# A change to a kernel

A Trainium2 kernel in raw Bass. Each change is traced through the code before it is run; then its result is given, and at the end why.

## The inputs

The reference program's inputs, by name, type and shape:

~~~text
x: float32 [3125, 256]
src: int32 [100000]
dst: int32 [100000]
edge_weight: float32 [100000]
L0_gnn_wq: float32 [256, 256]
L0_gnn_bq: float32 [256]
L0_gnn_wk: float32 [256, 256]
L0_gnn_bk: float32 [256]
L0_gnn_wv: float32 [256, 256]
L0_gnn_bv: float32 [256]
L0_gnn_ws: float32 [256, 256]
L0_gnn_bs: float32 [256]
L0_gnn_we: float32 [1, 1]
L0_gnn_be: float32 [1]
L0_gnn_g1: float32 [256]
L0_gnn_b1: float32 [256]
L0_gnn_g2: float32 [256]
L0_gnn_b2: float32 [256]
L0_gnn_w_ff1: float32 [256, 512]
L0_gnn_b_ff1: float32 [512]
L0_gnn_w_ff2: float32 [512, 256]
L0_gnn_b_ff2: float32 [256]
L0_ffn_router_w: float32 [32, 256]
L0_ffn_router_b: float32 [32]
L0_ffn_W1: float32 [32, 256, 64]
L0_ffn_b1: float32 [32, 64]
L0_ffn_W2: float32 [32, 64, 256]
L0_ffn_b2: float32 [32, 256]
~~~

## The kernel

This version passes the check below. Parts that the changes do not touch are left out, as marked.

~~~python
import concourse.bass as bass
from concourse import mybir
from contextlib import ExitStack
F32 = mybir.dt.float32
F32R = mybir.dt.float32r
BF16 = mybir.dt.bfloat16
I32 = mybir.dt.int32
U32 = mybir.dt.uint32
ALU = mybir.AluOpType
ACT = mybir.ActivationFunctionType
AX = mybir.AxisListType.X
N, D, E = 3125, 256, 100000
FF = 2 * D
NEXP, HID = 32, 64
EPS = 1e-5
RSQRT = float(0x5F3759DF)
NEWTON = 3
P = 128
TILE = 125
NT = N // TILE
KH = D // P
CHUNK = 128
SUB = 2
PC = 8
PP = 98
EROW = PC * CHUNK
NC = PP * PC
SPAN = SUB * CHUNK
PS = PC // SUB
NS = PP * PS
WIN = 5
NW = N // WIN
STEPS = -(-E // SPAN) + NW - 1
GROUP = 2
GC = GROUP * SUB
LOADG = 8
BODY = 2 * LOADG
NG = -(-STEPS // (BODY * GROUP)) * BODY
TURNS = NG // BODY
SLOTS = NG * GROUP
SBLK = SLOTS // P
LO = 128
ROW = NT * LO
DIST = 5
TABW = 2 * CHUNK + 3 * CHUNK // 2
BIG = 1e30
MAGIC = 12582912.0
SHIFT = 30.0
SCALE = float(D) ** -0.5
MT = (N + NEXP * (P - 1)) // P
ZROWS = MT * P // (2 * TURNS)
XROW = HID + 1
W_ROW = KH * HID + D + 1
SCH = [(c, min(512, ROW - c)) for c in range(0, ROW, 512)]
TRG = [(g, min(4, NT - g)) for g in range(0, NT, 4)]
class Order:
    def __init__(self, eng, sem, per=None):
        self.eng, self.sem, self.per, self.base, self.n = eng, sem, per, 0, 0
    def begin(self, t):
        self.base, self.n = t * self.per, 0
    def end(self):
        assert self.n == self.per, (self.n, self.per)
    def __call__(self, ins, mark=None):
        ins.then_inc(self.sem, 1)
        self.n += 1
        self.eng.wait_ge(self.sem, self.base + self.n)
        if mark is not None:
            self.eng.sem_inc(mark, 1)
def gnn_moe(nc, x, src, dst, edge_weight, wq, bq, wk, bk, wv, bv, ws, bs, we, be, g1, b1, g2, b2,
            w_ff1, b_ff1, w_ff2, b_ff2, router_w, router_b, W1, eb1, W2, eb2, out):
    ctx = ExitStack()
    with ctx:
        def sb(name, shape, dt=F32):
            return ctx.enter_context(nc.sbuf_tensor(name, shape, dt))
        def sem(name):
            return ctx.enter_context(nc.semaphore(name))
        def sem2(name):
            return [sem(name + "0"), sem(name + "1")]
        edge_tab = nc.dram_tensor("edge_tab", [NC, TABW], F32)
        term_rows = nc.dram_tensor("term_rows", [3, SLOTS * SUB, CHUNK], BF16)
        dist_dram = nc.dram_tensor("dist_dram", [DIST, LO], BF16)
        last_lin = nc.dram_tensor("last_lin", [NW], U32)
        adj = nc.dram_tensor("adj", [SLOTS * WIN, ROW], F32)
        xs_dram = nc.dram_tensor("xs_dram", [MT * P, D], F32)
        ys_dram = nc.dram_tensor("ys_dram", [MT * P, D], F32)
        w_dram = nc.dram_tensor("w_dram", [NEXP * P, W_ROW], F32)
        q_dram = nc.dram_tensor("q_dram", [NT, P, KH * TILE], F32)
# ... lines 88 to 95 left out
        before = sb("before", [P, P])
# ... lines 97 to 114 left out
        with nc.sbuf_tensor("kT", [P, KH, NT, LO], F32) as kT, nc.sbuf_tensor("tables", [P, KH * ROW], F32) as tables:
# ... lines 116 to 120 left out
        V = V_buf[0:TILE, :].rearrange("p (t d) -> p t d", d=D)
        x1 = sb("x1", [TILE, NT, D])
        ARENA = 19050
        arena = sb("arena", [P, ARENA])
        at = [0]
        def view(cols, rows_=P):
            at[0] += cols
            assert at[0] <= ARENA, at[0]
            return arena[0:rows_, at[0] - cols:at[0]]
        step_space = at[0]
        w_e, neg_e = view(EROW, PP), view(EROW + 1, PP)
        F_e, B_e, t_e, dstf = (view(EROW, PP) for _ in range(4))
        di, si = view(EROW, PP).bitcast(I32), view(EROW, PP).bitcast(I32)
        srcf, hi_e, sq_e, sqh_e = F_e, neg_e, w_e, B_e
        edges_only = at[0]
        tab_e = view(PC * TABW, PP).rearrange("p (k c) -> p k c", k=PC)
        codes_o, vals_o = tab_e[:, :, 0:CHUNK], tab_e[:, :, CHUNK:2 * CHUNK]
        terms_o = tab_e[:, :, 2 * CHUNK:TABW].bitcast(BF16).rearrange("p k (c e) -> p k c e", c=3)
        edges_end = at[0]
        gath = arena[:, 0:SBLK * SUB * TABW].rearrange("p (b u c) -> p b u c", b=SBLK, u=SUB)
        assert SBLK * SUB * TABW <= edges_only
        cmp_o = view(4 * P)
        s_row, o_row, iota_c = view(4 * P), view(4 * P), view(4 * P)
        cmp_s, s_row, o_row, iota_c = (v[:, 0:NS] for v in (cmp_o, s_row, o_row, iota_c))
        diag_flat = view(SBLK * P)
        diag = diag_flat.rearrange("p (b e) -> p b e", b=SBLK)
        s_diag = diag_flat[0:PP, 0:NS]
        e_diag = diag_flat[0:PP, NS:NS + 4 * PP]
        diag_c, diag_e = s_diag.rearrange("p (b e) -> p b e", b=PS), e_diag.rearrange("p (b e) -> p b e", b=4)
        c_row = view(SLOTS)
        code_tab, nval_tab = (tables[:, i * SLOTS * SUB:(i + 1) * SLOTS * SUB] for i in range(2))
        keep_tab = tables[:, 2 * SLOTS * SUB:2 * SLOTS * SUB + SLOTS]
        h = view(2 * D, TILE).rearrange("p (s d) -> p s d", s=2)
        hT, qs = (view(2 * KH * TILE).rearrange("p (s k t) -> p s k t", s=2, k=KH) for _ in range(2))
        at[0] = step_space
        STAGES = 4
        Xs = view(STAGES * GC * TILE).rearrange("p (s k m) -> p s k m", s=STAGES, k=GC)
        Ys = view(STAGES * GC * LO).rearrange("p (s k l) -> p s k l", s=STAGES, k=GC)
        stage = view(STAGES * GROUP * LO).rearrange("p (s k l) -> p s k l", s=STAGES, k=GROUP)
        assert at[0] <= SBLK * SUB * TABW
        at[0] = SBLK * SUB * TABW
        LOADW = LOADG * GC * CHUNK
        dist_rows = view(LOADW)[0:DIST, :].bitcast(BF16).rearrange("p (s c) -> p s c", s=2)
        assert at[0] <= edges_end
        at[0] = 0
        A_sb = view(2 * ROW).rearrange("p (s c) -> p s c", s=2)
        Z = view(2 * ROW).rearrange("p (s c) -> p s c", s=2)
        PT = view(2 * NT * TILE).rearrange("p (s j d) -> p s j d", s=2, j=NT)
        at[0] = 0
        def two(*shape):
            n = 2
            for d in shape:
                n *= d
            v = view(n)
            if len(shape) == 1:
                return v.rearrange("p (s c) -> p s c", s=2)
            return v.rearrange("p (s a c) -> p s a c", s=2, a=shape[0])
        gT, x1T, xfT = two(FF // P, TILE), two(KH, TILE), two(KH, TILE)
        x1c, xf = two(D), two(D)
        x_all = view(NT * D, TILE).rearrange("p (t d) -> p t d", d=D)
        xf_all = x_all
        owner = view(MT * NEXP).rearrange("p (j e) -> p j e", e=NEXP)
        RT = NT * NEXP
        k_flat = kT[:, :, :, :].rearrange("p k j l -> p (k j l)")
        lg, work, hot, total, upto, fresh = (k_flat[:, i * RT:(i + 1) * RT] for i in range(6))
        by_tile = lambda ap: ap.rearrange("p (t e) -> p t e", e=NEXP)
        by_exp = lambda ap: ap.rearrange("p (e t) -> p e t", t=NT)
        ES = 8
        xs, ws_e = (V_buf[:, a:a + ES * n].rearrange("p (s c) -> p s c", s=ES) for a, n in ((0, D), (ES * D, W_ROW + 1)))
        xsT, hid, ys = (view(ES * n).rearrange("p (s c) -> p s c", s=ES) for n in (KH * P, P, D))
        best, exp_of, pos = (view(NT, TILE) for _ in range(3))
        pos_i, own_row, oidx = view(NT, TILE).bitcast(U32), view(MT).bitcast(U32), view(ES).bitcast(U32)
        ntile, tincl, tbase, own = view(NEXP), view(NEXP), view(NEXP), view(MT)
        w1s, w2s = ws_e[:, :, 0:KH * HID], ws_e[:, :, KH * HID:W_ROW]
        fcol = sb("fcol", [P, PS])
        guards = sb("guards", [P, 2])
        cnt = sb("cnt", [P, SBLK])
        cidx = sb("cidx", [P, SUB, SBLK], U32)
# ... lines 199 to 205 left out
        qT = wq_sb[:, :, :].rearrange("p k n -> p (k n)")[:, 0:2 * KH * TILE].rearrange("p (s k t) -> p s k t", s=2, k=KH)
        st0 = tables[0:TILE, KH * ROW - 6 * NT:KH * ROW].rearrange("p (t c) -> p t c", c=6)
        assert 2 * SLOTS * SUB + SLOTS + 7 * NT <= KH * ROW
        st1 = wv_sb[0:TILE, 0, 0:6 * NT].rearrange("p (t c) -> p t c", c=6)
        small_at = [0]
        def small(cols):
            small_at[0] += cols
            return wk_sb[0:TILE, 0, small_at[0] - cols:small_at[0]]
# ... lines 214 to 218 left out
        var, dif = sb("var", [TILE, NT]), sb("dif", [TILE, NT])
        nmr = tables[0:TILE, KH * ROW - 7 * NT:KH * ROW - 6 * NT]
        mx, mxr, nmax, den, rden = (small(n) for n in (8, 1, 2, 2, 2))
        has = small(2)
        yt = ws_sb[0:TILE, 0, :]
        bank = [ctx.enter_context(nc.psum_tensor(f"bank{i}", [P, 512], F32)) for i in range(8)]
        XLOADS = 5
# ... lines 226 to 232 left out
        terms_stored = sem("terms_stored")
        code_set, idx_set, rel_set, tabT_done, tab_set, keep_set = (sem(n) for n in (
            "code_set", "idx_set", "rel_set", "tabT_done", "tab_set", "keep_set"))
        gath_in = [sem(f"gath_in{b}") for b in range(SBLK)]
        last_set, last_stored, last_in, arow_set = (sem(n) for n in ("last_set", "last_stored", "last_in", "arow_set"))
# ... lines 238 to 240 left out
        h_ready, hT_ps, hT_ready, kq_ps, vs_ps, k_ready, q_ready, vs_ready = (sem(n) for n in (
            "h_ready", "hT_ps", "hT_ready", "kq_ps", "vs_ps", "k_ready", "q_ready", "vs_ready"))
        q_stored = sem2("q_stored")
# ... lines 244 to 246 left out
        stored = [sem(f"stored{q}") for q in range(STAGES)]
# ... lines 248 to 265 left out
        NWB = NW // TILE
        NCONST = 8
# ... lines 268 to 273 left out
        def node_tile(v, t):
            return v[:, bass.ds(t, 1), :].rearrange("p t d -> p (t d)")
        R_LAG = 7
        KV_FIRST = 5
        def skewed(eng, front, back, pause=None):
            def pair(i):
                front(2 * i + 1, 1, i)
                back(2 * i, 0, i)
                front(2 * i + 2, 0, i + 1)
                back(2 * i + 1, 1, i)
# ... lines 284 to 292 left out
            back(NT - 1, 0, NT // 2)
        def pipeline(eng, *stages, n=NT, per=2):
            most = max(lag for _, lag in stages)
            begin = -(-(most + per + 1) // per)
            end = n // per
            def at_time(i, r):
                for step, lag in stages:
                    c = r - lag
                    if not (isinstance(i, int) and not 0 <= per * i + c < n):
                        step(per * i + c, c % per, i + c // per)
            for t in range(per * begin):
                at_time(t // per, t % per)
            with eng.Fori(begin, end) as i:
                for r in range(per):
                    at_time(i, r)
            for t in range(per * end, n + most):
                at_time(t // per, t % per)
        def staged(norm_, front, back):
            def step(t, s, u, v):
                if not (isinstance(t, int) and t + 1 >= NT):
                    front(t + 1, 1 - s, v)
                if not (isinstance(t, int) and t + 2 >= NT):
                    norm_(t + 2, s, u + 1)
                back(t, s, u)
# ... lines 317 to 322 left out
        def each(eng, step):
            for t in range(3):
                step(t, t % 2, t // 2)
            with eng.Fori(1, NT // 2) as i:
                step(2 * i + 1, 1, i)
                step(2 * i + 2, 0, i + 1)
        def turns(eng, step):
            def turn(i):
                for j in range(BODY):
                    step(i * BODY + j, j, i)
            turn(0)
            with eng.Fori(1, TURNS - 1) as i:
                turn(i)
            turn(TURNS - 1)
        def wait_from(eng, s, value):
            if not (isinstance(value, int) and value <= 0):
                eng.wait_ge(s, value)
        def product_bank(j):
            return bank[j % 2 + 4 * (j % STAGES // 2)]
        def j_bank(first, s):
            return first + s % 2
# ... lines 344 to 364 left out
        def _(sp):
# ... lines 366 to 386 left out
            for b in range(WIN):
                sp.dma_start(arow0[b:TILE:WIN, :], spread, allow_slow_non_contiguous=True).then_inc(last_in, 16)
            sp.wait_ge(code_set, 1)
            sp.wait_ge(val_set, 1)
# ... lines 391 to 397 left out
            def load_rows(n, s):
                sp.dma_start(dist_rows[2:DIST, s, :], term_rows.ap().rearrange("c i e -> c (i e)")[
                    :, bass.ds(n * LOADW, LOADW)]).then_inc(rows_in[s], 16)
# ... lines 401 to 404 left out
            def put(g, j, i):
                if j % LOADG == 0:
                    sp.dma_start(xs_dram.ap()[bass.ds((2 * i + j // LOADG) * ZROWS, ZROWS), :], zeros[0:ZROWS, 0:D]).then_inc(xs_zeroed, 16)
                if j % LOADG == LOADG - 2 and not (isinstance(i, int) and i == TURNS - 1):
                    sp.wait_ge(dist_done, g + 2)
                    load_rows(2 * i + j // LOADG + 2, j // LOADG)
                sp.wait_ge(sums_ready, g + 1)
                sp.dma_start(adj_v[:, bass.ds(g * GROUP, GROUP), :],
                             stage[0:TILE, j % STAGES, :, :]).then_inc(stored[j % STAGES], 16)
            turns(sp, put)
            def load_q(t, s, u):
                wait_from(sp, q_split, t - 1)
                sp.dma_start(qT[:, s, :, :].rearrange("p k t -> p (k t)"),
                             q_v[:, bass.ds(t, 1), :].rearrange("p t c -> p (t c)")).then_inc(q_in[s], 16)
                if isinstance(t, int):
                    for dst_ap, src_ap in w_parts[2 * t:2 * t + 2]:
                        sp.dma_start(dst_ap, src_ap, allow_slow_non_contiguous=True).then_inc(w_made, 16)
            sp.wait_ge(q_stored[0], 16 * (NT // 2 + 1))
            sp.wait_ge(q_stored[1], 16 * (NT // 2))
            each(sp, load_q)
            sp.wait_ge(x1_ready, NT)
# ... lines 426 to 429 left out
            def load_xs(j, s, u):
                wait_from(sp, xsT_ps, j - ES + 1)
                sp.dma_start(xs[:, s, :], node_tile(xs_v, j)).then_inc(xs_in[s], 16)
            def put_ys(j, s, u):
                sp.wait_ge(ys_set, j + 1)
                sp.dma_start(node_tile(ys_v, j), ys[:, s, :]).then_inc(ys_stored[s], 16)
            pipeline(sp, (load_xs, 0), (put_ys, 6), n=MT, per=ES)
            for i in range(XLOADS):
                c = slice(i * NT // XLOADS, (i + 1) * NT // XLOADS)
# ... lines 439 to 442 left out
        def _(pool):
# ... lines 444 to 446 left out
            pool.wait_ge(pool_ord, 2)
            nc.gpsimd.affine_select(out=ident[:, :], in_=ident[:, :], compare_op=ALU.not_equal, fill=1.0, base=0,
                                    pattern=[[-1, P]], channel_multiplier=1).then_inc(consts_set, 1)
            nc.gpsimd.memset(ones[:, :], 1.0).then_inc(consts_set, 1)
            nc.gpsimd.iota(iota_c[:, :], [[1, PS], [PS, PP]], base=0, channel_multiplier=0,
                           allow_small_or_imprecise_dtypes=True).then_inc(consts_set, 1)
            nc.gpsimd.iota(iota_row[:, :], [[1, P]], base=0, channel_multiplier=0,
                           allow_small_or_imprecise_dtypes=True).then_inc(consts_set, 1)
            nc.gpsimd.iota(step_col[:, :], [[P, SBLK]], base=0, channel_multiplier=1,
                           allow_small_or_imprecise_dtypes=True).then_inc(consts_set, 1)
            nc.gpsimd.iota(win_col[:, :], [[TILE, NWB]], base=0, channel_multiplier=1,
                           allow_small_or_imprecise_dtypes=True).then_inc(consts_set, 1)
            nc.gpsimd.memset(kT[:, :, :, TILE:LO], 0.0).then_inc(consts_set, 1)
            nc.gpsimd.memset(minus_half[:, :], -0.5).then_inc(consts_set, 1)
            pool.wait_ge(kv_params_in, 16 * len(first_params))
            pool.wait_ge(consts_set, NCONST)
            for k in range(KH):
                d = ws_sb[:, k, k * P:(k + 1) * P]
                nc.gpsimd.tensor_tensor(d, d, ident[:, :], ALU.add).then_inc(ws_set, 1)
            nc.gpsimd.affine_select(out=before[:, :], in_=before[:, :], compare_op=ALU.is_gt, fill=0.0, base=0,
                                    pattern=[[1, P]], channel_multiplier=-1).then_inc(ws_set, 1)
            pool.wait_ge(idx_set, 1)
            pool.wait_ge(tab_stored, 16)
            for b in range(SBLK):
                for u in range(SUB):
                    nc.gpsimd.indirect_dma_start(
                        gath[:, b, u, :], None, edge_tab.ap()[:, :],
                        bass.IndirectOffsetOnAxis(ap=cidx[:, u, b:b + 1], axis=0)).then_inc(gath_in[b], 16)
            nc.gpsimd.memset(dist_rows[0:2, :, :], 1.0).then_inc(ones_set, 1)
            pool.wait_ge(arow_set, 1)
            for q in range(STAGES):
                pool.wait_ge(stored[q], 16 * (NG // STAGES))
            def fetch(t, s, u):
                wait_from(pool, p_ready, t - 1)
                nc.gpsimd.tensor_copy(gidx[0:TILE, s:s + 1], arow[0:TILE, bass.ds(t, 1)]).then_inc(gidx_set, 1)
                pool.wait_ge(gidx_set, t + 1)
                pool.sem_inc(pool_mark, 1)
                nc.gpsimd.indirect_dma_start(
                    A_sb[0:TILE, s, :], None, adj.ap()[:, :],
                    bass.IndirectOffsetOnAxis(ap=gidx[0:TILE, s:s + 1], axis=0)).then_inc(a_in[s], 16)
            each(pool, fetch)
            def ffn_offset(t, s, u):
                pool.wait_ge(x1c_set, t + 1)
                pool.sem_inc(pool_mark, 1)
                nc.gpsimd.tensor_tensor(node_tile(x1, t), node_tile(x1, t), row["bf2"][0:TILE, :], ALU.add).then_inc(x1b_set, 1)
            def norm_offset(t, s, u):
                if isinstance(t, int) and t == 0:
                    for i in range(XLOADS):
                        pool.wait_ge(nodes_in[i], 32)
                nc.gpsimd.tensor_tensor(node_tile(x_all, t), node_tile(x_all, t), row["b2"][0:TILE, :], ALU.add).then_inc(xb_set, 1)
            def inverse_spread(rs, mv, s, done, t):
                nc.gpsimd.tensor_scalar_add(rs[:, s:s + 1], mv[:, s, 1:2], EPS).then_inc(done, 1)
                pool.wait_ge(done, 2 * t + 1)
                pool.sem_inc(pool_mark, 1)
                nc.gpsimd.tensor_tensor(rs[:, s:s + 1], rs[:, s:s + 1], minus_half[:, :], ALU.pow).then_inc(done, 1)
            def spread_2(t, s, u):
                pool.wait_ge(mv2_set, t + 1)
                pool.sem_inc(pool_mark, 1)
                inverse_spread(rs2, mv2, s, rs2_set, t)
            def spread_3(t, s, u):
                pool.wait_ge(mv3_set, t + 1)
                pool.sem_inc(pool_mark, 1)
                inverse_spread(rs3, mv3, s, rs3_set, t)
            pool.wait_ge(params_in, 16 * len(params))
            pipeline(pool, (spread_3, 6), (ffn_offset, 0), (spread_2, 4), (norm_offset, 4))
            pool.wait_ge(xs_zeroed, 16 * 2 * TURNS)
            pool.wait_ge(pos_set, 1)
            for t in range(NT):
                nc.gpsimd.indirect_dma_start(xs_dram.ap()[:, :], bass.IndirectOffsetOnAxis(ap=pos_i[:, t:t + 1], axis=0),
                                             xf_all[:, t, :], None).then_inc(xs_stored, 16)
            pool.wait_ge(w_made, 16 * len(w_parts))
            pool.wait_ge(own_set, 1)
            def weights(j, s, u):
                wait_from(pool, o_ps, j - ES + 1)
                nc.gpsimd.tensor_copy(oidx[:, s:s + 1], own_row[:, bass.ds(j, 1)]).then_inc(oidx_set, 1)
                pool.wait_ge(oidx_set, j + 1)
                pool.sem_inc(pool_mark, 1)
                nc.gpsimd.indirect_dma_start(ws_e[:, s, 0:W_ROW], None, w_dram.ap()[:, :],
                                             bass.IndirectOffsetOnAxis(ap=oidx[:, s:s + 1], axis=0)).then_inc(w_in[s], 16)
            pipeline(pool, (weights, 0), n=MT, per=ES)
            for s in range(ES):
                pool.wait_ge(ys_stored[s], 16 * (MT // ES))
            for i in range(XLOADS):
                for t in range(i * NT // XLOADS, (i + 1) * NT // XLOADS):
                    nc.gpsimd.indirect_dma_start(xf_all[:, t, :], None, ys_dram.ap()[:, :],
                                                 bass.IndirectOffsetOnAxis(ap=pos_i[:, t:t + 1], axis=0)).then_inc(gath_in[i], 16)
        @block.scalar
        def _(act):
# ... lines 535 to 544 left out
            def n_norm(t, s, u):
                wait_from(act, hT_ps, t - 1)
                nc.scalar.activation(h[:, s, :], node_tile(V, t), ACT.Identity, bias=nmr[:, bass.ds(t, 1)],
                                     scale=rstd[:, bass.ds(t, 1)]).then_inc(h_ready, 1)
            def n_front(t, s, u):
                act.wait_ge(hT_ps, t + 1)
                wait_from(act, vs_ps, t - 1)
                nc.scalar.copy(hT[:, s, :, :], bank[2 + s][:, 0:KH * TILE].rearrange("p (k t) -> p k t", k=KH)).then_inc(hT_ready, 1)
            def n_back(t, s, u):
# ... lines 554 to 558 left out
                if isinstance(t, int):
                    act.wait_ge(q_ready, 1)
                wait_from(act, q_stored[s], 16 * u)
                for m in range(KH):
                    ins = nc.scalar.activation(qs[:, s, m, :], bank[4 + s][:, (KH + m) * TILE:(KH + m + 1) * TILE], ACT.Identity,
# ... lines 564 to 569 left out
                act.dma_start(q_v[:, bass.ds(t, 1), :].rearrange("p t c -> p (t c)"),
                              qs[:, s, :, :].rearrange("p k t -> p (k t)")).then_inc(q_stored[s], 16)
            step = staged(n_norm, n_front, n_back)
            def turn_of_nodes(i):
                step(2 * i, 0, i, i)
                step(2 * i + 1, 1, i, i + 1)
# ... lines 576 to 587 left out
                def steps(tab):
                    return tab[:, b * SUB * P:(b + 1) * SUB * P].rearrange("p (i u) -> p i u", u=SUB)
# ... lines 590 to 592 left out
            def columns(g, j, i):
                s, q = j % 2, j % STAGES
                act.wait_ge(dist_done, g + 1)
                wait_from(act, prod_done, g - STAGES + 1)
                for k in range(GC):
                    i = g * GC + k
                    ins = nc.scalar.activation(Ys[:, q, k, :], bank[2 + s][:, k * LO:(k + 1) * LO], ACT.Relu,
                                               scale=nval_tab[:, bass.ds(i, 1)])
                ins.then_inc(y_ready, 1)
            turns(act, columns)
            def exps(t, s, b):
                c, n = SCH[b]
                ins = nc.scalar.activation(Z[0:TILE, s, c:c + n], Z[0:TILE, s, c:c + n], ACT.Exp, bias=nmax[:, s:s + 1])
                if b == len(SCH) - 1:
                    ins.then_inc(e_ready, 1)
            def key_parts(b):
                c, n = SCH[b]
                j = slice(c // LO, (c + n) // LO)
                nc.scalar.copy(k_hi[:, :, j, :], kT[:, :, j, :]).then_inc(k_hi_set, 1)
            def query_parts(t, s, u):
                act.wait_ge(q_in[s], 16 * (u + 1))
                wait_from(act, s_ready, len(SCH) * (t - 1))
                nc.scalar.copy(q_hi[:, s, :, :], qT[:, s, :, :]).then_inc(q_hi_set, 1)
# ... lines 616 to 631 left out
            act.wait_ge(k_ready, NT)
            act.wait_ge(sums_ready, NG)
            for b in range(len(SCH)):
                key_parts(b)
# ... lines 636 to 647 left out
            def f_pick(t, s, u):
                act.wait_ge(x1n_set, t + 1)
                wait_from(act, x1T_ps, t - 1)
                nc.scalar.copy(x1c[0:TILE, s, :], node_tile(x1, t)).then_inc(x1c_set, 1)
            def f_copy(t, s, u):
                act.wait_ge(x1T_ps, t + 1)
                wait_from(act, f1_ps, t - 1)
                nc.scalar.copy(x1T[:, s, :, :], bank[s][:, 0:KH * TILE].rearrange("p (k t) -> p k t", k=KH)).then_inc(x1T_set, 1)
            def f_gelu(t, s, u):
                act.wait_ge(f1_ps, t + 1)
                wait_from(act, f2_ps, t - 1)
                for m in range(FF // P):
                    ins = nc.scalar.activation(gT[:, s, m, :], bank[2 + s][:, m * TILE:(m + 1) * TILE], ACT.Gelu_apprx_tanh,
                                               bias=bf1_col[:, m:m + 1])
                ins.then_inc(g_set, 1)
            def r_pick(t, s, u):
                act.wait_ge(xf_set, t + 1)
                wait_from(act, xfT_ps, t - 1)
                nc.scalar.copy(xf[0:TILE, s, :], node_tile(xf_all, t)).then_inc(xfc_set, 1)
            def r_copy(t, s, u):
                act.wait_ge(xfT_ps, t + 1)
                wait_from(act, lg_ps, t - 1)
                nc.scalar.copy(xfT[:, s, :, :], bank[6 + s][:, 0:KH * TILE].rearrange("p (k t) -> p k t", k=KH)).then_inc(xfT_set, 1)
            pipeline(act, (f_pick, 0), (r_copy, R_LAG + 1), (f_gelu, 1), (f_copy, 0), (r_pick, R_LAG))
            act.wait_ge(ones_row, 1)
            def e_copy(j, s, u):
                act.wait_ge(xsT_ps, j + 1)
                wait_from(act, hid_ps, j - ES + 1)
                nc.scalar.copy(xsT[:, s, :], bank[j_bank(0, s)][:, 0:KH * P]).then_inc(xsT_set, 1)
            def e_relu(j, s, u):
                act.wait_ge(hid_ps, j + 1)
                wait_from(act, o_ps, j - ES + 1)
                nc.scalar.activation(hid[0:HID, s, :], bank[j_bank(2, s)][0:HID, 0:P], ACT.Relu,
                                     bias=w2s[0:HID, s, D:D + 1]).then_inc(hid_set, 1)
            pipeline(act, (e_relu, 2), (e_copy, 0), n=MT, per=ES)
        @block.vector
        def _(dve):
            V_ = nc.vector
# ... lines 686 to 690 left out
            def rounded(ap, in_ap, mul, add):
                od(V_.tensor_scalar(ap, in_ap, mul, add, ALU.mult, ALU.add))
                od(V_.tensor_scalar_add(ap, ap, MAGIC))
                od(V_.tensor_scalar_add(ap, ap, -MAGIC))
            def statistics(st, t0=0, t1=NT):
                st = st[:, t0:t1, :]
                mean_, dif_, var_, rstd_ = (v[:, t0:t1] for v in (mean, dif, var, rstd))
                od(V_.tensor_tensor(mean_, st[:, :, 1], st[:, :, 4], ALU.add))
                od(V_.tensor_scalar_mul(mean_, mean_, 0.5))
                od(V_.tensor_tensor(dif_, st[:, :, 1], st[:, :, 4], ALU.subtract))
                od(V_.tensor_tensor(var_, st[:, :, 2], st[:, :, 5], ALU.add))
                od(V_.scalar_tensor_tensor(dif_, dif_, 0.25, dif_, ALU.mult, ALU.mult))
                od(V_.tensor_scalar(var_, var_, 1.0 / D, EPS, ALU.mult, ALU.add))
                od(V_.tensor_tensor(var_, var_, dif_, ALU.add))
                od(V_.tensor_single_scalar(rstd_.bitcast(I32), var_.bitcast(I32), 1, ALU.logical_shift_right))
                od(V_.tensor_scalar(rstd_.bitcast(I32), rstd_.bitcast(I32), -1.0, RSQRT, ALU.mult, ALU.add))
                for _ in range(NEWTON):
                    od(V_.tensor_tensor(dif_, rstd_, rstd_, ALU.mult))
                    od(V_.tensor_tensor(dif_, dif_, var_, ALU.mult))
                    od(V_.tensor_scalar(dif_, dif_, -0.5, 1.5, ALU.mult, ALU.add))
                    od(V_.tensor_tensor(rstd_, rstd_, dif_, ALU.mult))
            def st_tile(st, t):
                return st[:, bass.ds(t, 1), :].rearrange("p t c -> p (t c)")
            def normalised(out_ap, in_ap, t):
                return V_.tensor_scalar(out_ap, in_ap, mean[:, bass.ds(t, 1)], rstd[:, bass.ds(t, 1)],
                                        ALU.subtract, ALU.mult)
# ... lines 717 to 805 left out
            od(V_.scalar_tensor_tensor(pmod[:, :], pmod[:, :], -float(WIN), step_col[:, 0:1], ALU.mult, ALU.add))
            dve.wait_ge(last_in, 16 * WIN)
            od(V_.tensor_copy(arowf[0:TILE, :], arow0[0:TILE, :]))
            od(V_.tensor_scalar_add(arowf[0:TILE, :], arowf[0:TILE, :], pmod[0:TILE, 0:1]))
# ... lines 810 to 815 left out
            V_.tensor_tensor(keep_tab[:, 1:SLOTS], c_row[:, 1:SLOTS], c_row[:, 0:SLOTS - 1],
                             ALU.subtract).then_inc(keep_set, 1)
            dve.wait_ge(keep_set, 1)
            dve.wait_ge(tab_set, SBLK)
            dve.wait_ge(terms_stored, 16 * SUB * SBLK)
            def one_hot(g, s, k):
                cols = slice(k * SUB, (k + 1) * SUB)
                ins = V_.tensor_tensor(Xs[:, s, cols, :], iota_row[:, 0:TILE].unsqueeze(1).to_broadcast([P, SUB, TILE]),
                                       code_tab[:, bass.ds(g * GC + k * SUB, SUB)].unsqueeze(2).to_broadcast([P, SUB, TILE]),
                                       ALU.is_equal)
                if k == GROUP - 1:
                    ins.then_inc(x_ready, 1)
# ... lines 828 to 830 left out
            def sums(g, j, i):
                q = j % STAGES
                dve.wait_ge(prod_done, g + 1)
                wait_from(dve, stored[q], 16 * ((BODY // STAGES) * i + j // STAGES))
                for k in range(GROUP):
                    first = isinstance(g, int) and g == 0 and k == 0
                    if k:
                        dve.wait_ge(sum_ord, g * (GROUP - 1) + k)
                    elif not first:
                        dve.wait_ge(sums_ready, g)
                    prev = stage[0:TILE, q, k - 1, :] if k else stage[0:TILE, (q - 1) % STAGES, GROUP - 1, :]
                    ps = product_bank(j)[0:TILE, k * LO:(k + 1) * LO]
                    if first:
                        ins = V_.tensor_copy(stage[0:TILE, q, k, :], ps)
                    else:
                        ins = V_.scalar_tensor_tensor(stage[0:TILE, q, k, :], prev,
                                                      keep_tab[0:TILE, bass.ds(g * GROUP + k, 1)], ps, ALU.mult, ALU.add)
                    ins.then_inc(sum_ord if k < GROUP - 1 else sums_ready, 1)
                    if not (isinstance(i, int) and i == TURNS - 1 and j > BODY - STAGES):
                        one_hot(g + STAGES - 1, (q - 1) % STAGES, k)
            turns(dve, sums)
            f_ord = Order(dve, front_ord, 1)
            b_ord = Order(dve, back_ord, 6)
            dve.wait_ge(params_in, 16 * len(params))
            def key_rest(b):
                c, n = SCH[b]
                j = slice(c // LO, (c + n) // LO)
                dve.wait_ge(k_hi_set, b + 1)
                V_.tensor_tensor(k_lo[:, :, j, :], kT[:, :, j, :], k_hi[:, :, j, :].bitcast(F32), ALU.subtract).then_inc(k_split, 1)
            def query_rest(t, s, u):
                dve.wait_ge(q_hi_set, t + 1)
                V_.tensor_tensor(q_lo[:, s, :, :], qT[:, s, :, :], q_hi[:, s, :, :].bitcast(F32), ALU.subtract).then_inc(q_split, 1)
            def exclude(t, s, u):
                dve.wait_ge(a_in[s], 16 * (u + 1))
                wait_from(dve, tr_ready, len(TRG) * (t - 1))
                V_.tensor_scalar(Z[0:TILE, s, :], A_sb[0:TILE, s, :], 0.0, -BIG, ALU.is_equal, ALU.mult).then_inc(excluded, 1)
            def guard(t, s, u):
                f_ord.begin(t)
                dve.wait_ge(excluded, t + 1)
                for b, (c, n) in enumerate(SCH):
                    dve.wait_ge(s_ready, len(SCH) * t + b + 1)
                    dve.sem_inc(dve_mark, 1)
                    V_.tensor_tensor_reduce(out=Z[0:TILE, s, c:c + n], in0=bank[b % 4][0:TILE, 0:n], in1=Z[0:TILE, s, c:c + n],
                                            scale=1.0, scalar=-BIG, op0=ALU.add, op1=ALU.max,
                                            accum_out=mx[:, b:b + 1]).then_inc(s_used, 1)
                dve.wait_ge(s_used, len(SCH) * (t + 1))
                f_ord(V_.tensor_reduce(mxr[:, :], mx[:, 0:len(SCH)], AX, ALU.max))
                V_.tensor_scalar(nmax[:, s:s + 1], mxr[:, :], -1.0, SHIFT, ALU.mult, ALU.add).then_inc(nmax_set, 1)
                f_ord.end()
            def weigh(t, s, u):
                dve.wait_ge(e_ready, t + 1)
                V_.tensor_tensor_reduce(out=Z[0:TILE, s, :], in0=Z[0:TILE, s, :], in1=A_sb[0:TILE, s, :], scale=1.0,
                                        scalar=0.0, op0=ALU.mult, op1=ALU.add, accum_out=den[:, s:s + 1]).then_inc(p_ready, 1)
            def back(t, s, u):
                b_ord.begin(t)
                dve.wait_ge(p_ready, t + 1)
                b_ord(V_.tensor_scalar(has[:, s:s + 1], den[:, s:s + 1], 0.0, None, ALU.is_gt))
                b_ord(V_.tensor_scalar_max(rden[:, s:s + 1], den[:, s:s + 1], 1e-37))
                b_ord(V_.reciprocal(rden[:, s:s + 1], rden[:, s:s + 1]))
                dve.wait_ge(attn_done, t + 1)
                V_.scalar_tensor_tensor(yt[:, :], bank[6 + s][0:TILE, 0:D], rden[:, s:s + 1], node_tile(x1, t),
                                        ALU.mult, ALU.add).then_inc(o_used, 1)
                dve.wait_ge(o_used, t + 1)
                b_ord(V_.scalar_tensor_tensor(yt[:, :], row["bv"][0:TILE, :], has[:, s:s + 1], yt[:, :], ALU.mult, ALU.add))
                b_ord(V_.tensor_tensor(node_tile(x1, t), yt[:, :], row["bs"][0:TILE, :], ALU.add), dve_mark)
                b_ord(V_.bn_stats(st_tile(st1, t), node_tile(x1, t)))
                dve.sem_inc(x1_ready, 1)
                b_ord.end()
            for b in range(len(SCH)):
                key_rest(b)
            pipeline(dve, (guard, 1), (back, 3), (query_rest, 0), (weigh, 1), (exclude, 0))
            statistics(st1)
            od(V_.memset(hid[HID:XROW, :, :], 1.0))
            dve.sem_inc(ones_row, 1)
            def x1_scale(t, s, u):
                v = node_tile(x1, t)
                V_.scalar_tensor_tensor(v, v, mean[:, bass.ds(t, 1)], row["g1"][0:TILE, :], ALU.subtract, ALU.mult).then_inc(
                    x1s_set, 1)
            def x1_offset(t, s, u):
                v = node_tile(x1, t)
                dve.wait_ge(x1s_set, t + 1)
                V_.scalar_tensor_tensor(v, v, rstd[:, bass.ds(t, 1)], row["b1"][0:TILE, :], ALU.mult, ALU.add).then_inc(x1n_set, 1)
            def y2_sum(t, s, u):
                dve.wait_ge(f2_ps, t + 1)
                dve.wait_ge(x1b_set, t + 1)
                V_.tensor_tensor(node_tile(x1, t), bank[4 + s][0:TILE, 0:D], node_tile(x1, t), ALU.add).then_inc(y2_used, 1)
            def y2_stats(t, s, u):
                dve.wait_ge(y2_used, t + 1)
                dve.sem_inc(dve_mark, 1)
                V_.bn_stats(st2[:, s, :], node_tile(x1, t)).then_inc(st2_set, 1)
            def y2_var(t, s, u):
                dve.wait_ge(st2_set, t + 1)
                dve.sem_inc(dve_mark, 1)
                V_.bn_aggr(mv2[:, s, :], st2[:, s, :]).then_inc(mv2_set, 1)
            def x2_scale(t, s, u):
                v = node_tile(x1, t)
                dve.wait_ge(rs2_set, 2 * t + 2)
                V_.scalar_tensor_tensor(v, v, mv2[:, s, 0:1], row["g2"][0:TILE, :], ALU.subtract, ALU.mult).then_inc(x2s_set, 1)
            def x2_sum(t, s, u):
                v = node_tile(x1, t)
                dve.wait_ge(x2s_set, t + 1)
                dve.wait_ge(xb_set, t + 1)
                V_.scalar_tensor_tensor(v, v, rs2[:, s:s + 1], node_tile(x_all, t), ALU.mult, ALU.add).then_inc(x2_set, 1)
            def x2_stats(t, s, u):
                dve.wait_ge(x2_set, t + 1)
                dve.sem_inc(dve_mark, 1)
                V_.bn_stats(st3[:, s, :], node_tile(x1, t)).then_inc(st3_set, 1)
            def x2_var(t, s, u):
                dve.wait_ge(st3_set, t + 1)
                wait_from(dve, xf_set, t - 1)
                dve.sem_inc(dve_mark, 1)
                V_.bn_aggr(mv3[:, s, :], st3[:, s, :]).then_inc(mv3_set, 1)
            def r_norm(t, s, u):
                dve.wait_ge(rs3_set, 2 * t + 2)
                V_.tensor_scalar(node_tile(xf_all, t), node_tile(x1, t), mv3[:, s, 0:1], rs3[:, s:s + 1],
                                 ALU.subtract, ALU.mult).then_inc(xf_set, 1)
            def r_logits(t, s, u):
                dve.wait_ge(lg_ps, t + 1)
                V_.tensor_tensor(node_tile(by_tile(lg), t)[0:TILE, :], bank[6 + s][0:TILE, D:D + NEXP], row["rb"][0:TILE, :],
                                 ALU.add).then_inc(lg_set, 1)
            pipeline(dve, (r_logits, R_LAG + 3), (x2_var, 6), (y2_sum, 4), (x1_scale, 0), (x2_scale, 5), (y2_stats, 4), (x1_offset, 0),
                     (x2_sum, 5), (r_norm, 7), (y2_var, 4), (x2_stats, 5))
            dve.wait_ge(lg_set, NT)
            lg_t, work_t, hot_t = (by_tile(ap)[0:TILE] for ap in (lg, work, hot))
            e_bc = iota_row[0:TILE, 0:NEXP].unsqueeze(1).to_broadcast([TILE, NT, NEXP])
            def over_experts(ap):
                return ap[:, :].unsqueeze(2).to_broadcast([TILE, NT, NEXP])
            FAR = 1024.0
# ... lines 959 to 990 left out
            def e_out(j, s, u):
                dve.wait_ge(o_ps, j + 1)
                wait_from(dve, ys_stored[s], 16 * u)
                V_.tensor_scalar_max(ys[:, s, :], bank[j_bank(4, s)][:, 0:D], 0.0).then_inc(ys_set, 1)
# ... lines 995 to 1000 left out
        def _(pe):
# ... lines 1002 to 1004 left out
            def transposed(src_ap, ps):
                for k in range(KH):
                    ins = tr(ps[:, k * TILE:(k + 1) * TILE], src_ap[:, k * P:(k + 1) * P], ident[0:TILE, 0:TILE])
                return ins
            pe.wait_ge(kv_params_in, 16 * len(first_params))
            pe.wait_ge(ws_set, KH)
            def n_front(t, s, u):
                pe.wait_ge(h_ready, t + 1)
                wait_from(pe, hT_ready, t - 1)
                transposed(h[:, s, :], bank[2 + s]).then_inc(hT_ps, 1)
# ... lines 1015 to 1029 left out
            def spread():
                pe.wait_ge(diag_set, 1)
                mm(bank[0][:, 0:NS], ones[0:PP, :], s_diag, start=True, stop=True).then_inc(rows_bc, 1)
                pe.wait_ge(diag_set, 2)
                mm(bank[1][:, 0:4 * PP], ones[0:PP, :], e_diag, start=True, stop=True).then_inc(rows_bc, 1)
# ... lines 1035 to 1053 left out
            pe.wait_ge(ones_set, 1)
            pe.wait_ge(keep_set, 1)
            pe.wait_ge(tab_set, SBLK)
            def distances(g, s, j, loads):
                if j % LOADG == 0:
                    pe.wait_ge(rows_in[j // LOADG], 16 * loads)
                wait_from(pe, y_ready, g - 1)
                for k in range(GC):
                    c = ((j % LOADG) * GC + k) * CHUNK
                    ins = mm(bank[2 + s][:, k * LO:(k + 1) * LO], dist_rows[:, j // LOADG, c:c + CHUNK], dist_rhs[:, :],
                             start=True, stop=True)
                ins.then_inc(dist_done, 1)
            distances(0, 0, 0, 1)
            distances(1, 1, 1, 1)
            def product(g, j, i):
                s = j % 2
                pe.wait_ge(y_ready, g + 1)
                if not (isinstance(i, int) and i == TURNS - 1 and j >= BODY - 2):
                    distances(g + 2, s, (j + 2) % BODY, i + 1 + (j + 2) // BODY)
                pe.wait_ge(x_ready, g + 1)
                wait_from(pe, sums_ready, g - STAGES + 1)
                for k in range(GC):
                    o = product_bank(j)[0:TILE, k // SUB * LO:(k // SUB + 1) * LO]
                    ins = mm(o, Xs[:, j % STAGES, k, :], Ys[:, j % STAGES, k, :], start=(k % SUB == 0), stop=(k % SUB == SUB - 1))
                ins.then_inc(prod_done, 1)
            turns(pe, product)
            pe.wait_ge(sums_ready, NG)
            pe.wait_ge(k_ready, NT)
            def front(t, s, u):
                pe.wait_ge(q_split, t + 1)
                for b, (c, n) in enumerate(SCH):
                    ahead = len(SCH) - 4
                    wait_from(pe, s_used, len(SCH) * t + (b - 3 if b >= 4 else min(b + 1 - ahead, 0)))
                    if isinstance(t, int) and t == 0:
                        pe.wait_ge(k_split, b + 1)
# ... lines 1089 to 1093 left out
                    ins.then_inc(s_ready, 1)
            def back(t, s, u):
                wait_from(pe, o_used, t - 1)
                pe.wait_ge(p_ready, t + 1)
                def weigh(g):
                    j0, n = TRG[g]
                    pe.wait_ge(pt_ready, len(TRG) * t + g + 1)
                    for j in range(j0, j0 + n):
                        ins = mm(bank[6 + s][0:TILE, 0:D], PT[0:TILE, s, j, :], V[:, j, :], start=(j == 0), stop=(j == NT - 1))
                    return ins
                for g, (j0, n) in enumerate(TRG):
                    wait_from(pe, pt_ready, len(TRG) * t + (g - 1 if g >= 2 else 0))
                    for j in range(n):
                        ins = tr(bank[4 + g % 2][0:TILE, j * TILE:(j + 1) * TILE],
                                 Z[0:TILE, s, (j0 + j) * LO:(j0 + j) * LO + TILE], ident[0:TILE, 0:TILE])
                    ins.then_inc(tr_ready, 1)
                    if g:
                        weigh(g - 1)
                weigh(len(TRG) - 1).then_inc(attn_done, 1)
            skewed(pe, front, back)
            pe.wait_ge(s_used, len(SCH) * NT)
# ... lines 1115 to 1117 left out
            def f_tr(t, s, u):
                pe.wait_ge(x1c_set, t + 1)
                wait_from(pe, x1T_set, t - 1)
                transposed(x1c[0:TILE, s, :], bank[s]).then_inc(x1T_ps, 1)
            def f_1(t, s, u):
                pe.wait_ge(x1T_set, t + 1)
                wait_from(pe, g_set, t - 1)
                for m in range(FF // P):
                    for k in range(KH):
                        ins = mm(bank[2 + s][:, m * TILE:(m + 1) * TILE], wf1_sb[:, k, m * P:(m + 1) * P], x1T[:, s, k, :],
                                 start=(k == 0), stop=(k == KH - 1))
                ins.then_inc(f1_ps, 1)
            def f_2(t, s, u):
                pe.wait_ge(g_set, t + 1)
                wait_from(pe, y2_used, t - 1)
                for m in range(FF // P):
                    ins = mm(bank[4 + s][0:TILE, 0:D], gT[:, s, m, :], wf2_sb[:, m, :], start=(m == 0), stop=(m == FF // P - 1))
                ins.then_inc(f2_ps, 1)
            def r_tr(t, s, u):
                pe.wait_ge(xfc_set, t + 1)
                wait_from(pe, lg_set, t - 1)
                transposed(xf[0:TILE, s, :], bank[6 + s]).then_inc(xfT_ps, 1)
            def r_logits(t, s, u):
                pe.wait_ge(xfT_set, t + 1)
                for k in range(KH):
                    ins = mm(bank[6 + s][0:TILE, D:D + NEXP], xfT[:, s, k, :], rw_sb[:, k, :], start=(k == 0), stop=(k == KH - 1))
                ins.then_inc(lg_ps, 1)
# ... lines 1145 to 1155 left out
            def e_tr(j, s, u):
                pe.wait_ge(xs_in[s], 16 * (u + 1))
                wait_from(pe, xsT_set, j - 1)
                for k in range(KH):
                    ins = tr(bank[j_bank(0, s)][:, k * P:(k + 1) * P], xs[:, s, k:D:KH], ident[:, :])
                ins.then_inc(xsT_ps, 1)
            def e_1(j, s, u):
                pe.wait_ge(xsT_set, j + 1)
                pe.wait_ge(w_in[s], 16 * (u + 1))
                wait_from(pe, hid_set, j - 1)
                for k in range(KH):
                    ins = mm(bank[j_bank(2, s)][0:HID, 0:P], w1s[:, s, k * HID:(k + 1) * HID], xsT[:, s, k * P:(k + 1) * P],
                             start=(k == 0), stop=(k == KH - 1))
                ins.then_inc(hid_ps, 1)
            def e_2(j, s, u):
                pe.wait_ge(hid_set, j + 1)
                wait_from(pe, ys_set, j - 1)
                mm(bank[j_bank(4, s)][:, 0:D], hid[0:XROW, s, :], w2s[0:XROW, s, 0:D], start=True, stop=True).then_inc(o_ps, 1)
            pipeline(pe, (e_1, 2), (e_tr, 0), (e_2, 3), n=MT, per=ES)
    return nc
_INS = ['x', 'src', 'dst', 'edge_weight', 'L0_gnn_wq', 'L0_gnn_bq', 'L0_gnn_wk', 'L0_gnn_bk', 'L0_gnn_wv', 'L0_gnn_bv',
# ... lines 1177 to 1179 left out
def kernel(**inputs):
# ... lines 1181 to 1186 left out
    for name in _INS:
        a = _np.ascontiguousarray(inputs[name])
        arrays[f"in_{name}"] = a
        args.append(nc.dram_tensor(f"in_{name}", a.shape, _mybir.dt.from_np(a.dtype), kind="ExternalInput").ap())
    out = nc.dram_tensor("out_0", (3125, 256), _mybir.dt.float32, kind="ExternalOutput").ap()
# ... lines 1192 to 1195 left out
~~~

## The check

Each version is built for the chip and then run in the instruction-level simulator with its race detector on. The run must end, and the outputs must be finite and agree with the reference within bounds. A version can fail by a data race, a semaphore race, a deadlock, NaN or inf, wrong values, a read of memory that it has not written, or a refusal by the build. The simulator fills memory that was never written with NaN and refuses most reads of bytes that still belong to an earlier tile.

## Change 1, to the kernel above

~~~diff
--- before.py
+++ after.py
@@ -162,10 +162,12 @@
         LOADW = LOADG * GC * CHUNK
         dist_rows = view(LOADW)[0:DIST, :].bitcast(BF16).rearrange("p (s c) -> p s c", s=2)
         assert at[0] <= edges_end
+        step_end = at[0]
         at[0] = 0
+        PT = view(2 * NT * TILE).rearrange("p (s j d) -> p s j d", s=2, j=NT)
+        Z = view(2 * ROW).rearrange("p (s c) -> p s c", s=2)
         A_sb = view(2 * ROW).rearrange("p (s c) -> p s c", s=2)
-        Z = view(2 * ROW).rearrange("p (s c) -> p s c", s=2)
-        PT = view(2 * NT * TILE).rearrange("p (s j d) -> p s j d", s=2, j=NT)
+        assert at[0] - 2 * ROW >= step_end
         at[0] = 0
         def two(*shape):
             n = 2
@@ -474,9 +476,14 @@
                         bass.IndirectOffsetOnAxis(ap=cidx[:, u, b:b + 1], axis=0)).then_inc(gath_in[b], 16)
             nc.gpsimd.memset(dist_rows[0:2, :, :], 1.0).then_inc(ones_set, 1)
             pool.wait_ge(arow_set, 1)
+            pool.wait_ge(keep_set, 1)
+            last_group = (2 * TILE // WIN + NS - 2) // GROUP
             for q in range(STAGES):
-                pool.wait_ge(stored[q], 16 * (NG // STAGES))
+                pool.wait_ge(stored[q], 16 * (last_group // STAGES + 1))
             def fetch(t, s, u):
+                if isinstance(t, int) and t == 2:
+                    for q in range(STAGES):
+                        pool.wait_ge(stored[q], 16 * (NG // STAGES))
                 wait_from(pool, p_ready, t - 1)
                 nc.gpsimd.tensor_copy(gidx[0:TILE, s:s + 1], arow[0:TILE, bass.ds(t, 1)]).then_inc(gidx_set, 1)
                 pool.wait_ge(gidx_set, t + 1)
@@ -898,12 +905,16 @@
                 b_ord.end()
             for b in range(len(SCH)):
                 key_rest(b)
-            pipeline(dve, (guard, 1), (back, 3), (query_rest, 0), (weigh, 1), (exclude, 0))
-            statistics(st1)
+            def early_statistics(t, s, u):
+                if isinstance(t, int) and t == NT - 1:
+                    statistics(st1, 0, NT - 2)
+            pipeline(dve, (guard, 1), (back, 3), (early_statistics, 2), (query_rest, 0), (weigh, 1), (exclude, 0))
             od(V_.memset(hid[HID:XROW, :, :], 1.0))
             dve.sem_inc(ones_row, 1)
             def x1_scale(t, s, u):
                 v = node_tile(x1, t)
+                if isinstance(t, int) and t == 3:
+                    statistics(st1, NT - 2, NT)
                 V_.scalar_tensor_tensor(v, v, mean[:, bass.ds(t, 1)], row["g1"][0:TILE, :], ALU.subtract, ALU.mult).then_inc(
                     x1s_set, 1)
             def x1_offset(t, s, u):
~~~

### Trace

1. The diff, hunk by hunk.
 - Hunk 1 records `step_end` and reorders three arena views from A_sb, Z, PT to PT, Z, A_sb, with an assert.
 - Hunk 2 makes the pool wait on `keep_set`, then on `stored[q]` up to `last_group` only. The full `stored` wait moves into `fetch` at t == 2.
 - Hunk 3 splits `statistics(st1)`. Tiles 0..22 are done inside the attention pipeline at lag 2; tiles 23 and 24 are done in `x1_scale` at t == 3.

2. Arena columns (fp32).
 - Edge phase: `edges_only` is 8193, `edges_end` 11777, cmp_o ends at 12289, s_row 12801, o_row 13313, iota_c 13825, diag 14849, c_row 15873, h 16385, hT 16885, qs 17385.
 - Step phase: Xs 0..2000, Ys ..4048, stage ..5072, dist_rows 7168..11264, so `step_end` = 11264.
 - New views: PT 0..6250 (slot 1 from 3125), Z 6250..12650, A_sb 12650..19050 (slot 1 from 15850).
 - The total is 19050 = ARENA, and 12650 >= 11264, so both asserts hold.

3. Does the early threshold cover tiles 0 and 1? They hold windows 0..49, and a window's last slot is at most NS-1+49 = 391+49 = 440, which is group 220. The code gives (50+390)//2 = 220 and 220//4+1 = 56 stores per q, covering groups 0..223. The formula is sound. For partial counts, `sums` waits `stored[q]` at 16*(g//4) before rewriting a stage, so one store per semaphore is in flight. The value 896 therefore means 56 whole stores, which meets the DMA page's warning about shared semaphores.

4. Does the early fetch collide in DRAM with later `put` writes? The gather names all of `adj`, but its indices for tiles 0 and 1 select slots at or below 440, while the pending writes go to slots from 448. The touched rows are disjoint.

5. Is stage overwritten while its last stores are in flight? PT slot 0 (0..3125) misses stage at 4048..5072; PT slot 1 covers it.
 - PT slot 1 needs PE `back(1)`, which `pair(0)` places after `front(2)`.
 - `front(2)` at b = 6 waits `s_used` >= 7*2+3 = 17, which comes from `guard(2)`.
 - `guard(2)` waits `excluded` 3, hence `a_in` of fetch 2, which follows the full `stored` wait.
 That chain orders it, with the start of `skewed` partly left out.

6. Z over dist_rows: `exclude(0)` follows `sums` on the vector queue, whose last `prod_done` wait is 512, so the PE reads are over. PT slot 0 over Xs and Ys is written after PE transposes, which follow all products. These close.

7. Does the loop stall? Fetch 2 waits `p_ready` 1, from `weigh(0)` at r = 1, and the stores, which need only the step loop. `exclude(2)` comes at the end of r = 2. `front(1)` needs `guard(1)`, which follows `exclude(1)` at r = 1. No cycle appears.

8. A_sb slot 0 (12650..15850) lies over s_row, o_row, iota_c, diag and most of c_row. `pool.wait_ge(keep_set, 1)` closes the c_row read on the vector engine. A stored group also implies that the earlier tables were built.

9. A_sb slot 1 (15850..19050) lies over the c_row tail, h, hT and qs.
 - The h and hT readers are node-phase work on PE. The order against the step loop is partly left out, but a stored group follows `columns` on the scalar queue.
 - qs is read by a DMA: `act.dma_start(q_v[...], qs[:, s, :, :]...).then_inc(q_stored[s], 16)`. Issuing it orders nothing about its completion; the DMA page says only the full semaphore count does.

10. Who waits for the last qs stores? `n_back` waits `q_stored[s]` at 16*u before rewriting a slot. For t = 24 (s 0, u 12) that is 192, for t = 23 (s 1, u 11) it is 176. These cover stores up to t = 22 and t = 21. The final stores bring the counts to 208 and 192. The only printed waits for those are on SP, `sp.wait_ge(q_stored[0], 16 * (NT // 2 + 1))` and its partner, placed after `turns(sp, put)`.

11. Does the pool inherit that wait before fetch 1? Fetch 1 waits `wait_from(pool, p_ready, 0)`, which emits nothing, and then `gidx_set`. Before it come `arow_set`, `keep_set` and `stored[q]` at 896. Those counts come from puts that SP issued before its `q_stored` waits. Fetch 0 and 1 can thus write while nothing printed has observed the t = 23 and t = 24 stores. Fetch 1's gather writes columns 15850..19050 on partitions 0..124, including qs at 16885..17385. The old placement had PT there, written only after scores that need `q_in`, hence after SP's wait; the old A_sb was at 0..6400. The reorder loses that protection. Lines 564-569 and 576-592 of the scalar block are left out and could hold a wait on `q_stored`.

12. Early statistics: with most = 3 the unrolled tail runs r = 24..27. At r = 26 the list runs `back(23)`, then `early_statistics(24)`, so st1 tiles 0..22 are complete under `b_ord` waits. Inside `Fori` t is not an int, so nothing is emitted there, and `od` counts statically.

13. Late statistics: the second pipeline has most = 10 and begin = 7, so x1_scale(3) is in the unrolled prologue at r = 3. Tiles 0..2 use means already computed; tiles 23 and 24 are scaled much later. Each `od` waits after its instruction, satisfying the vector page's read-after-write warning.

14. Later overlays: x_all (3024..9424) is loaded after SP's `x1_ready` NT wait, and back(24) waited `attn_done` 25. The hid memset (13264..14288) is now over A_sb, whose last reader, weigh, is earlier on the same queue and waited for: `back(24)` waits `p_ready` 25. Both close.

15. Weighing: deadlock, values, space and statistics hold. The one printed access without an ordering line is fetch 1's write over qs against the last q-store reads. In real time those stores should be long done, but a detector judging by semaphores should report it. The forecast is a data race, tempered by the omitted scalar lines.

Verdict before the run: it fails with a data race (chance of passing: 39 in 100).

### Result

The version failed with a data race.

~~~text
RaceCondition: Single-core race (core 0)
WRITE(arena) without proper synchronization with prior op READ(arena) that updates q_stored0 to 208, but this WRITE only waited on q_stored0 >= 192. Both are SDMA packets (numbered per (queue, engine) ring, over the whole run, in the order their producers registered them): prior is packets on HWDGE queue of Activation (qActDynamicHW) engines 0,1,2,3,4,5,6,7,8,9,10,11,12,13,14,15 (#45 on engine 0); current is packets on SWDGE queue 0 (qPoolDynamic) engines 5,6,7,8,9 (#17 on engine 0): different DMA queues, and nothing but a waited semaphore orders packets across queues. Remedy: wait the earlier [cut]
Prior Instruction I-1815 : ACT DMACopy wait:S[q_ready]>=26 out=[dt.float32@q_dram_set+768000:[[250, 128], [1, 250]]] in=[dt.float32@arena_set+16885:[[19050, 128], [1, 250]]] queue=qActDynamicHW mode=Copy oob_is_err=True cce_op=AluOpType.bypass single_packet=False ant_dge_precooked=True  update:S[q_stored0]+=16
Current Instruction I-710 :  PL DMACopy out=[dt.float32@arena_set+15850:[[19050, 125], [1, 3200]]] in=[dt.float32@adj_set:[[3200, 5120], [1, 3200]], dt.uint32@gidx_set+1:[[2, 125], [1, 1]], R[Pool_last_index_708]] queue=qPoolDynamic mode=Copy oob_is_err=True cce_op=AluOpType.bypass single_packet=False ant_dge_precooked=False  update:S[a_in1]+=16
~~~

## Trying a fix

Step 11 found it: I-710 is fetch 1's gather into `A_sb` slot 1 at column 15850, and I-1815 reads `qs` at 16885 for t = 24. Pool has only `q_stored0` >= 192 behind it and needs 208; `q_stored1` needs 192, its own total, for t = 23.

~~~diff
--- before.py
+++ after.py
@@ -478,4 +478,6 @@
             pool.wait_ge(arow_set, 1)
             pool.wait_ge(keep_set, 1)
+            pool.wait_ge(q_stored[0], 16 * (NT // 2 + 1))
+            pool.wait_ge(q_stored[1], 16 * (NT // 2))
             last_group = (2 * TILE // WIN + NS - 2) // GROUP
             for q in range(STAGES):
~~~

The two waits ask for 208 and 192, the totals of 13 and 12 stores, so every read of `qs` has ended before either early fetch. The stores need none of the pool's work behind these waits, so no cycle arises. The layout and the early fetch stay. The remaining risk is a hidden second race: the gather names all of `adj` while `put` still writes later rows, and left-out readers of the tables under `A_sb` are likely, but not certainly, ordered. Chance of passing: 83 in 100.

The patched version passed the check.

With the waits for 208 and 192 in place the check finds no other order missing; the patched version was not run on a chip. It cures the fault and keeps the layout, the early fetches and the split statistics, though no hunk was tested alone. `fetch` 0 now waits too, although its slot, columns 12650 to 15850, misses `qs`; the waits could stand before `fetch` 1 alone.

## Why change 1 failed

The rule, from the DMA page of the Trainium skill, is that a DMA's semaphore shows it finished with its bytes only at the full completion count. Nothing but a waited semaphore orders these two DMAs, which are on two queues. Before the change `PT` slot 1 lay over `qs`, and its first write came behind scores whose queries SP loaded after its own `q_stored` waits. On a chip the order is equally unguaranteed. The store is issued before hundreds of step groups, so actual overlap is unlikely.

The trace in hindsight. Steps 10 and 11 decided it, and their values hold. They rested on left-out scalar lines; the result settles that none of them gave the pool the missing wait.

The message names only `q_stored0`. The same gap on `q_stored1`, from 176 to 192, follows from the printed lines unless a left-out line waits for it, and no run shows it alone. Step 15's "should be long done" is an estimate that no run shows.

The failing run stopped at this race and left step 4 open. The patched version still names all of `adj` in the early gathers and passes, so the check accepts them beside the later puts.

To carry over. When an arena view is moved or its first write is made earlier, list every DMA that may still read or write the old tenant of those bytes. Check that the new writer inherits a wait for the full count of the last such DMA, not only the slot-reuse wait one store short.
